# Re-timing of the convolution pipeline: first carry-state steps started during projection, and gather, factor and gate steps re-slotted on the Vector, Tensor and GpSimd queues

A Trainium2 kernel in raw Bass, reviewed for correctness before it was run.

## The reference

~~~python
import numpy as np
import jax
import jax.numpy as jnp
def _softmax(x, axis=-1):
    return jax.nn.softmax(x, axis=axis)
def _gelu(x):
    return jax.nn.gelu(x, approximate=True)
def _silu(x):
    return jax.nn.silu(x)
def _sigmoid(x):
    return jax.nn.sigmoid(x)
def _layernorm(x, axis=-1, eps=1e-05):
    m = jnp.mean(x, axis=axis, keepdims=True)
    v = jnp.var(x, axis=axis, keepdims=True)
    return (x - m) / jnp.sqrt(v + eps)
def _scatter_add(tgt, idx, src, axis=0):
    return tgt.at[idx].add(src)
def _segment_sum(src, seg, n):
    return jax.ops.segment_sum(src, seg, n)
kernel_name = 'mk_seq_postln_d1_jaxref_r4_444ed0'
def setup_inputs(seed: int=0):
    np.random.seed(seed)
    _w = jnp.asarray
    def _L0_attn_setup():
        import jax, jax.numpy as jnp
        import numpy as np
        STAGES = 3
        CAUSAL = True
        def sine_positional_encoding(T, D, dtype=jnp.float32):
            pos = jnp.arange(T, dtype=dtype)[:, None]
            i = jnp.arange(D)[None, :]
            angle = pos / jnp.power(jnp.asarray(10000.0, dtype), (2 * (i // 2)).astype(dtype) / D)
            return jnp.where(i % 2 == 0, jnp.sin(angle), jnp.cos(angle))
        key = jax.random.key(seed)
        kX, kWp, kbp, kWf, kbf = jax.random.split(key, 5)
        B, T, D = (4, 1024, 256)
        X = jax.random.normal(kX, (B, T, D), dtype=jnp.float32)
        Wp = jax.random.normal(kWp, (D, (STAGES + 1) * D), dtype=jnp.float32) / np.sqrt(D)
        bp = jnp.zeros(((STAGES + 1) * D,), dtype=jnp.float32)
        Wf = jax.random.normal(kWf, (D, STAGES * D), dtype=jnp.float32) / np.sqrt(D)
        bf = jnp.zeros((STAGES * D,), dtype=jnp.float32)
        return {'X': X, 'Wp': Wp, 'bp': bp, 'Wf': Wf, 'bf': bf}
    _L0_attn_in = _L0_attn_setup()
    def _L0_ffn_setup():
        import jax, jax.numpy as jnp
        import numpy as np
        DIM = 256
        HIDDEN = 768
        SCALE = 1.0 / 127.0
        def _dequant(w_int, dtype):
            return w_int.astype(dtype) * jnp.asarray(SCALE, dtype)
        key = jax.random.key(seed)
        k_x, k_g, k_u, k_d = jax.random.split(key, 4)
        x = jax.random.normal(k_x, (4, 512, DIM), dtype=jnp.float32)
        w_gate = jax.random.randint(k_g, (HIDDEN, DIM), -127, 128, dtype=jnp.int32)
        w_up = jax.random.randint(k_u, (HIDDEN, DIM), -127, 128, dtype=jnp.int32)
        w_down = jax.random.randint(k_d, (DIM, HIDDEN), -127, 128, dtype=jnp.int32)
        return {'x': x, 'w_gate': w_gate, 'w_up': w_up, 'w_down': w_down}
    _L0_ffn_in = _L0_ffn_setup()
    _d = {'L0_attn_X': _L0_attn_in['X'], 'L0_attn_Wp': _L0_attn_in['Wp'], 'L0_attn_bp': _L0_attn_in['bp'], 'L0_attn_Wf': _L0_attn_in['Wf'], 'L0_attn_bf': _L0_attn_in['bf'], 'L0_ffn_w_gate': _L0_ffn_in['w_gate'], 'L0_ffn_w_up': _L0_ffn_in['w_up'], 'L0_ffn_w_down': _L0_ffn_in['w_down']}
    _x0 = _d['L0_attn_X']
    _d['L0_attn_X'] = jax.random.normal(jax.random.fold_in(jax.random.key(seed), 1), (4, 2048, 256), dtype=_x0.dtype)
    del _x0
    return _d
def reference(L0_attn_X, L0_attn_Wp, L0_attn_bp, L0_attn_Wf, L0_attn_bf, L0_ffn_w_gate, L0_ffn_w_up, L0_ffn_w_down):
    def _L0_attn_ref(X, Wp, bp, Wf, bf):
        import jax, jax.numpy as jnp
        import numpy as np
        STAGES = 3
        CAUSAL = True
        def sine_positional_encoding(T, D, dtype=jnp.float32):
            pos = jnp.arange(T, dtype=dtype)[:, None]
            i = jnp.arange(D)[None, :]
            angle = pos / jnp.power(jnp.asarray(10000.0, dtype), (2 * (i // 2)).astype(dtype) / D)
            return jnp.where(i % 2 == 0, jnp.sin(angle), jnp.cos(angle))
        B, T, D = X.shape
        xp = (jnp.einsum('btd,de->bte', X, Wp) + bp).reshape(B, T, STAGES + 1, D)
        pos = sine_positional_encoding(T, D, X.dtype)
        f = (pos @ Wf + bf).reshape(T, STAGES, D)
        if CAUSAL:
            xp = jnp.concatenate([xp, jnp.zeros_like(xp)], axis=1)
            f = jnp.concatenate([f, jnp.zeros_like(f)], axis=0)
        L = xp.shape[1]
        F = jnp.fft.rfft(f, axis=0)
        y = xp[:, :, 0, :]
        for i in range(STAGES):
            conv = jnp.fft.irfft(jnp.fft.rfft(y, axis=1) * F[None, :, i, :], n=L, axis=1)
            y = conv * xp[:, :, i + 1, :]
        return y[:, :T, :] if CAUSAL else y
    def _L0_ffn_ref(x, w_gate, w_up, w_down):
        import jax, jax.numpy as jnp
        import numpy as np
        DIM = 256
        HIDDEN = 768
        SCALE = 1.0 / 127.0
        def _dequant(w_int, dtype):
            return w_int.astype(dtype) * jnp.asarray(SCALE, dtype)
        wg = _dequant(w_gate, x.dtype)
        wu = _dequant(w_up, x.dtype)
        wd = _dequant(w_down, x.dtype)
        gate = jnp.einsum('bsd,hd->bsh', x, wg)
        up = jnp.einsum('bsd,hd->bsh', x, wu)
        h = jax.nn.silu(gate) * up
        return jnp.einsum('bsh,dh->bsd', h, wd)
    x = L0_attn_X
    x = _layernorm(x + _L0_attn_ref(x, L0_attn_Wp, L0_attn_bp, L0_attn_Wf, L0_attn_bf), axis=-1)
    x = _layernorm(x + _L0_ffn_ref(x, L0_ffn_w_gate, L0_ffn_w_up, L0_ffn_w_down), axis=-1)
    return x
_drawn_inputs = setup_inputs
def setup_inputs(seed=0):
    import zlib
    import numpy as np
    out = dict(_drawn_inputs(seed))
    spreads = {'L0_attn_bp': (0.0, 0.1), 'L0_attn_bf': (0.0, 0.1)}
    factors = {}
    for name, (base, spread) in spreads.items():
        noise = np.random.default_rng([zlib.crc32(name.encode()), seed]).standard_normal(out[name].shape)
        drawn = base * np.exp(spread * noise) if base else spread * noise
        out[name] = jnp.asarray(drawn.astype(out[name].dtype))
    for name, factor in factors.items():
        out[name] = (out[name] * factor).astype(out[name].dtype)
    return out
~~~

## The kernel before

This version passed the check below.

Parts that the change does not touch are left out, as marked.

~~~python
from contextlib import ExitStack
import numpy as np
import concourse.bass as bass
from concourse import mybir
F32 = mybir.dt.float32
F16 = mybir.dt.float16
I32 = mybir.dt.int32
F32R = mybir.dt.float32r
ALU = mybir.AluOpType
ACT = mybir.ActivationFunctionType
P = 128
NB, T, D = 4, 2048, 256
NS = 3
NA = T // P
NG, CG = 4, 64
W = NB * CG
KEEP = 47
NF = P // 2
NU = NS * NG
NE = NA - 1
NQ, CQ = 8, 8
QW = CQ * NB
NSUB, CS = 4, 16
NPAIR = NA // 2
NGATE = NPAIR + 1
TSLOT = 3
XTS = 3
XSS = 4
PBK = 4
KT = D // P
NL = 2 * P
HID = 768
HM = HID // P
NTOK = NB * P
NSEG = 8
EPS = 1e-5
XS = 2.0 ** 10
HS = 2.0 ** -2
QS = 1.0 / 127.0
def program(nc, XT, X, WP, BP, WF, BFC, BFR, POSR, CM, CB, EF, EI, ONES, IDENT, WGT, WUT, WDT, OUT):
    fscr_ap = nc.dram_tensor("filter_rows", [NS * D, NL * 2], F16).ap()
    gate_ap = nc.dram_tensor("gates", [NS, NA, P, NG * W], F32).ap()
    with ExitStack() as ctx:
        def sb(name, shape, dt=F32, scope=ctx):
            return scope.enter_context(nc.sbuf_tensor(name, shape, dt))
        def sem(name):
            return ctx.enter_context(nc.semaphore(name))
# ... lines 48 to 51 left out
        bank = [ctx.enter_context(nc.psum_tensor(f"bank{i}", [P, 512], F32)) for i in range(8)]
# ... lines 53 to 77 left out
        wfx = sb("wfx", [P, NU, 2, CG])
        bfr = sb("bfr", [P, NS * D])
        prod = sb("prod", [P, 3, 2, W])
        xt = sb("xt", [P, XTS, KT, NB, P])
# ... lines 82 to 92 left out
        xs = sb("xs", [P, XSS, 2, KT, P], F32R)
        bp = sb("bp", [P, (NS + 1) * D])
        posr = sb("posr", [P, 2, 2, P])
        bfc = sb("bfc", [P, NS * D // P])
        cb = sb("cb", [P, 2])
        cm = sb("cm", [P, 2, P])
        wf = sb("wf", [P, 2, NS * D])
        st0 = sb("st0", [P, 2, NG, W])
        yh0 = sb("yh0", [P, NA, W], F16)
# ... lines 102 to 105 left out
        with nc.sbuf_tensor("wps", [P, 2, KT, (NS + 1) * D], F32R) as wps:
# ... lines 107 to 115 left out
        st = (st0, toep[:, 2].rearrange("p c l -> p (c l)").bitcast(F32).rearrange("p (s g w) -> p s g w", s=2, g=NG))
        frow = yl0[:].rearrange("p a w -> p (a w)")[:, 0:NS * D // P * NL * 2].rearrange("p (m l h) -> p m l h", h=2, l=NL)
        ftmp = yh1[:].rearrange("p a w -> p (a w)").bitcast(F32)[:, 0:NS * D]
        b_state, b_out, b_y, b_norm = bank[1], bank[4:6], bank[6], bank[7]
        b_proj = bank[2:6]
# ... lines 121 to 133 left out
        f_stored = sem("f_stored")
        wfx_ready = sem("wfx_ready")
        xt_in = [sem(f"xt_in{k}") for k in range(XTS)]
        x0_in = [sem(f"x0_in{b}") for b in range(NB)]
# ... lines 138 to 197 left out
        NT = NA * NB
# ... lines 199 to 221 left out
        with nc.Block() as block:
# ... lines 223 to 345 left out
            def _(pe):
                def project(n):
# ... lines 348 to 358 left out
                    mm.then_inc(proj_done, 1)
                def state(u, k):
                    n = u * NE + k
                    e0 = k if turned(u // NG) else NA - 1 - k
                    if k == 0:
# ... lines 364 to 366 left out
                    for q, (e, v) in enumerate(((0, yh), (0, yl), (1, yh))):
                        mm = pe.matmul(b_state[:, 0:W], ef[:, e0, e, :], v[u % 2][:, k, :],
                                       start=(k == 0 and q == 0), stop=(k == NE - 1 and q == 2), skip_group_check=True)
                    mm.then_inc(st_done, 1)
                def toeplitz(u, q, part):
# ... lines 372 to 396 left out
                def readout(u, a):
                    n = u * NE + a - 1
                    m = u * NPAIR + (a - 1) // 2
                    e0 = NA - 1 - a if turned(u // NG) else a
                    half = (a - 1) % 2
# ... lines 402 to 411 left out
                        for b in range(NB):
                            mm = pe.transpose(b_t[t][:, b * P:(b + 1) * P], x1n[:, 0, b, t * P:(t + 1) * P], ident[:])
                        mm.then_inc(tr_done, 1)
                def ffn_up(k, m, wt, dst):
                    if k == 0:
                        pe.wait_ge(xh_ready, KT)
                        pe.wait_ge(xl_ready, KT)
                    else:
                        pe.wait_ge(xh_in[k % 2], turns(k))
                        pe.wait_ge(xl_in[k % 2], turns(k))
                    for t in range(KT):
                        for v in (xh, xl):
                            mm = pe.matmul(dst[:, :], wt[:, t, m * P:(m + 1) * P], v[:, k % 2, :, t, :],
                                           start=(t == 0 and v is xh), stop=(t == KT - 1 and v is xl))
                    return mm
                def gate_part(k, m):
                    if m >= 2 or k >= 1:
                        pe.wait_ge(sg_ready, k * HM + m - 1)
                    ffn_up(k, m, wg, b_g[m % 2]).then_inc(g_done, 1)
                def up_part(k, m):
                    if m >= 2 or k >= 1:
                        pe.wait_ge(hf_ready, k * HM + m - 1)
                    ffn_up(k, m, wu, b_u[m % 2]).then_inc(u_done, 1)
                def down(k):
                    pe.wait_ge(hh_ready, k * HM + HM)
                    pe.wait_ge(hl_ready, k * HM + HM)
                    pe.wait_ge(zz_ready, k * 2 + 1)
                    for b in range(NB):
                        for m in range(HM):
                            for h in (hh, hl):
                                mm = pe.matmul(b_d[b // 2][:, (b % 2) * D:(b % 2 + 1) * D],
                                               h[:, k % 2, m, b * P:(b + 1) * P], wd[:, m, :],
                                               start=(m == 0 and h is hh), stop=(m == HM - 1 and h is hl))
                        if b % 2:
                            mm.then_inc(d_done, 1)
                def down_last(k):
                    pe.wait_ge(zz_ready, k * 2 + 1)
                    for m in range(HM):
                        pe.wait_ge(hh_ready, k * HM + m + 1)
                        if m < HM - 1:
                            pe.wait_ge(hl_ready, k * HM + m + 1)
                        else:
                            pe.wait_ge(hl_last, 1)
                        for b in range(NB):
                            for h in (hh, hl):
                                mm = pe.matmul(b_d[b // 2][:, (b % 2) * D:(b % 2 + 1) * D],
                                               h[:, k % 2, m, b * P:(b + 1) * P], wd[:, m, :],
                                               start=(m == 0 and h is hh and b % 2 == 0),
                                               stop=(m == HM - 1 and h is hl), skip_group_check=True)
                            if m == HM - 1 and b % 2:
                                mm.then_inc(d_done, 1)
                for n in range(NT):
                    project(n)
                    if n == 5:
                        pe.wait_ge(s_wf, 48)
                        for m in range(6):
                            for h in range(2):
                                mm = pe.matmul(bank[m // 3][:, m % 3 * P:(m % 3 + 1) * P], wf[:, h, m * P:(m + 1) * P],
                                               posr[:, turned(m // 2), h, :], start=(h == 0), stop=(h == 1))
                            mm.then_inc(f_done, 1)
                    if 14 <= n < 14 + NS:
                        i = n - 14
                        pe.wait_ge(s_cm, 48)
                        pe.wait_ge(f_tmp, 6)
                        for h in range(2):
                            mm = pe.matmul(c_bank[i][:, 0:D], cm[:, h, :], wf[:, h, i * D:(i + 1) * D],
                                           start=(h == 0), stop=(h == 1))
                        mm.then_inc(c_done, 1)
                pe.wait_ge(wp_lo, 3)
                pe.wait_ge(s_ones, 16)
                pe.wait_ge(s_tab, 64)
                pe.wait_ge(wfx_ready, 4 * NS)
                for n in range(NT):
                    project(NT + n)
                    if n == 6:
                        norm(0)
                    if n == 9:
                        pe.wait_ge(norm_sum, 1)
                        norm(1)
                    if n % 6 == 0 and 2 <= n // 6 <= NQ + 1:
                        toeplitz(0, n // 6 - 2, 0)
                        toeplitz(0, n // 6 - 2, 1)
                for u in range(NU + 1):
                    for k in range(NA):
                        if k == 0 and 1 <= u < NU:
                            toeplitz(u, NQ - 1, 1)
                        if k == 1 and u < NU:
                            state(u, 1)
                        if u + 1 < NU:
                            if k % 2:
                                toeplitz(u + 1, k // 2, 0)
                            elif k:
                                toeplitz(u + 1, k // 2 - 1, 1)
                        if k == 1 and u + 2 < NU:
                            pe.wait_ge(norm_sum, u + 2)
                            norm(u + 2)
                        if k == 10 and u == NU - 1:
                            pe.wait_ge(id_in, 16)
                            pe.wait_ge(toep_out, NU * NQ)
                            transposes()
                        if u < NU and k < NE and k != 1:
                            state(u, k)
                        if k >= 2 and u < NU:
                            readout(u, k - 1)
                        if k == NA - 1 and u == NU - 1:
                            readout(u, NA - 1)
                        if k == 14 and u == NU - 1:
                            pe.wait_ge(w_cast, 6)
                            pe.wait_ge(norm_sum, NU)
                            gate_part(0, 0)
                        if k == NA - 1 and u == NU - 1:
                            up_part(0, 0)
                            gate_part(0, 1)
                            pe.wait_ge(mult_done, NU * NE)
                            up_part(0, 1)
                        if k == 0 and 1 <= u < NU:
                            readout(u - 1, NA - 1)
                for k in range(NA):
                    for m in range(HM):
                        if m >= 2 or k >= 1:
                            gate_part(k, m)
                            up_part(k, m)
                        if m == 2:
                            if k >= 1:
                                if k == 1:
                                    pe.wait_ge(z_done, NU * NPAIR)
                                down(k - 1)
                down_last(NA - 1)
            @block.scalar
            def _(act):
                def split(n):
                    m, b = n // NB, n % NB
                    if m == 0:
                        act.wait_ge(x0_in[b], 16)
                    elif b == 0:
                        act.wait_ge(xt_in[m % XTS], (m // XTS + (m % XTS > 0)) * 16)
                    if n >= XSS:
                        act.wait_ge(proj_done, n - XSS + 1)
                    src = xt[:, m % XTS][:, :, b, ::-1] if n < NT else xt[:, m % XTS][:, :, b, :]
                    nc.scalar.activation(xs[:, n % XSS, 0], src, ACT.Copy).then_inc(x_hi, 1)
                def weights(ks, cols):
                    nc.scalar.activation(wps[:, 0, ks, cols], wp[:, ks, cols], ACT.Copy).then_inc(wp_hi, 1)
                def first_square(i):
                    s, g = i // NG, i % NG
                    act.wait_ge(proj_used, NB * (2 * s + 2))
                    if i:
                        act.wait_ge(sq_done, i)
                    nc.scalar.activation(junk, y[:, g, 2 * s:2 * s + 2, :], ACT.Square,
                                         accum_out=nrm[:, g, s:s + 1]).then_inc(sq_done, 1)
                def high(u, q):
                    if q == 0:
                        act.wait_ge(scale_ready, u + 1)
                        if u >= 2:
                            act.wait_ge(st_done, (u - 1) * NE)
                    if u * NQ + q >= 1:
                        act.wait_ge(yl_ready, u * NQ + q)
                    cols = slice(q * QW, (q + 1) * QW)
                    nc.scalar.activation(b_y[:, :].rearrange("p (a w) -> p a w", w=QW), y[:, u % NG, :, cols], ACT.Copy,
                                         scale=scale(u)).then_inc(ys_ready, 1)
                    nc.scalar.activation(yh[u % 2][:, :, cols], y[:, u % NG, :, cols], ACT.Copy,
                                         scale=scale(u)).then_inc(yh_ready, 1)
                def evacuate(u, q):
                    m = u * NQ + q
                    act.wait_ge(toep_done, m + 1)
                    nc.scalar.activation(
                        y[:, u % NG, :, q * QW:(q + 1) * QW].rearrange("p a (c b) -> p c a b", b=NB),
                        b_toep(u, q)[:, :].rearrange("p (c a b) -> p c a b", c=CQ, b=NB), ACT.Copy,
                        scale=unscale(u)).then_inc(toep_out, 1)
                def square(u, s):
                    act.wait_ge(gated, u * NGATE + s + 2)
                    nc.scalar.activation(gate[:, 2 * s:2 * s + 2], y[:, u % NG, 2 * s:2 * s + 2], ACT.Square,
                                         accum_out=nrm[:, u % NG, s:s + 1]).then_inc(sq_done, 1)
                def cast(e):
                    act.wait_ge(w_in[e % 4], (e // 4 + 1) * 16)
                    nc.scalar.activation(wq[:, e // 2, e % 2 * HID:(e % 2 + 1) * HID], wi[:, e % 4], ACT.Copy).then_inc(
                        w_cast, 1)
                def split_first():
                    act.wait_ge(tr_done, KT)
                    for t in range(KT):
                        nc.scalar.activation(xh[:, 0, :, t, :], b_t[t][:, :].rearrange("p (b n) -> p b n", b=NB), ACT.Copy,
                                             scale=XS).then_inc(xh_ready, 1)
                def split_x(k):
                    act.wait_ge(x1n_ready, k * NB + NB)
# ... lines 595 to 597 left out
                def silu(k, m):
                    act.wait_ge(g_done, k * HM + m + 1)
                    if m >= 3 or k >= 1:
                        act.wait_ge(hf_ready, k * HM + m - 2)
                    nc.scalar.activation(sg[:, m % 3, :], b_g[m % 2][:, :], ACT.Silu, scale=QS / XS).then_inc(sg_ready, 1)
# ... lines 603 to 621 left out
                for n in range(NT):
# ... lines 623 to 647 left out
                    if n % 2 == 1 and n >= 13:
                        first_square((n - 13) // 2)
                act.wait_ge(wfx_ready, 4 * NS)
                act.wait_ge(f_done, 6)
                for n in range(NT):
# ... lines 653 to 715 left out
            def _(dve):
# ... lines 717 to 720 left out
                def collect(n):
# ... lines 722 to 735 left out
                    else:
                        nc.vector.tensor_tensor(
                            st[s].rearrange("p s g (c b) -> p (s g c) b", b=NB)[:, :, b],
                            src[:, :], bp[:, 2 * D:4 * D], ALU.add).then_inc(proj_used, 1)
                def factors(u):
                    dve.wait_ge(norm_done, u + 1)
                    nc.vector.tensor_reduce(total[:], b_norm[:, 0:NSEG], mybir.AxisListType.X,
# ... lines 743 to 750 left out
                    nc.vector.tensor_scalar(iscl[:, k:k + 1], ebits[:], float(1 << 23), float(55 << 23),
                                            ALU.mult, ALU.add).then_inc(scale_ready, 1)
                def multiply(u, k):
                    n = u * NE + k
                    dve.wait_ge(st_done, n + 1)
                    if n >= 3:
# ... lines 757 to 761 left out
                def coefficients(i):
# ... lines 763 to 765 left out
                    for r in range(2):
                        rows = slice(r * NF, (r + 1) * NF)
                        for half in (slice(0, NF), slice(NF, P)):
                            nc.vector.scalar_tensor_tensor(
# ... lines 770 to 772 left out
                                in1=c_bank[i][rows, 0:D].rearrange("p (g c) -> p g c", c=CG), op0=ALU.mult,
                                op1=ALU.subtract if r == 1 and turned(i) else ALU.add).then_inc(wfx_ready, 1)
                def gather(u, j):
                    m = u * NPAIR + j
                    a, count = 1 + 2 * j, 2 if j < NPAIR - 1 else 1
                    if j == 0:
                        dve.wait_ge(toep_out, NQ * (u + 1))
                    dve.wait_ge(r_done, u * NE + a - 1 + count)
                    nc.vector.scalar_tensor_tensor(
                        out=y[:, u % NG, a:a + count, :],
# ... lines 783 to 791 left out
                def row_stats(src, slot, count):
                    for b in range(NB):
                        last = nc.vector.bn_stats(bst[:, slot, b, :], src[:, b, :])
                    last.then_inc(stats, 1)
                    dve.wait_ge(stats, count)
                    if count >= 2:
                        dve.wait_ge(rstd, count - 1 if count < 5 or count >= 2 * NA - 2 else count - 2)
                    nc.vector.memset(tick[:, 0:1], 0.0)
                    for b in range(NB):
                        last = nc.vector.bn_aggr(mv[:, slot, b, :], bst[:, slot, b, :])
                    last.then_inc(mean_ready, 1)
                def stats1(k, count):
                    dve.wait_ge(x1_ready, k + 1)
                    row_stats(x1[:, k % 2], 0, count)
                def low_first():
                    for t in range(KT):
                        dve.wait_ge(xh_ready, t + 1)
                        nc.vector.scalar_tensor_tensor(
                            out=xl[:, 0, :, t, :], in0=b_t[t][:, :].rearrange("p (b n) -> p b n", b=NB), scalar=XS,
                            in1=xh[:, 0, :, t, :], op0=ALU.mult, op1=ALU.subtract).then_inc(xl_ready, 1)
                def low_x(k):
                    dve.wait_ge(xhn_ready, k)
                    if k >= 3:
                        dve.wait_ge(xl_in[k % 2], turns(k - 2))
                    nc.vector.scalar_tensor_tensor(out=xln[:, k % 2], in0=x1n[:, k % 3], scalar=XS, in1=xhn[:, k % 2],
                                                   op0=ALU.mult, op1=ALU.subtract).then_inc(xln_ready, 1)
                def product(k, m):
                    dve.wait_ge(u_done, k * HM + m + 1)
                    dve.wait_ge(sg_ready, k * HM + m + 1)
                    if m >= 3 or k >= 1:
                        dve.wait_ge(hl_ready, k * HM + m - 2)
                    nc.vector.scalar_tensor_tensor(out=hf[:, m % 3, :], in0=b_u[m % 2][:, :], scalar=HS * QS / XS,
                                                   in1=sg[:, m % 3, :], op0=ALU.mult, op1=ALU.mult).then_inc(hf_ready, 1)
                def sum2_half(k, h):
                    dve.wait_ge(d_done, k * 2 + h + 1)
                    nc.vector.scalar_tensor_tensor(
                        out=(zz if k < NA - 1 else zl)[:, 2 * h:2 * h + 2, :], in0=b_d[h][:, :].rearrange("p (b c) -> p b c", b=2),
                        scalar=QS / HS, in1=x1n[:, k % 3, 2 * h:2 * h + 2, :], op0=ALU.mult,
                        op1=ALU.add).then_inc(zz_ready, 1)
                def sum2(k):
                    dve.wait_ge(oo_ready, k * NB + 1)
                    for h in range(2):
                        sum2_half(k, h)
                def stats2(k, count):
                    dve.wait_ge(zz_ready, k * 2 + 2 + 1)
                    row_stats(zz, 1, count)
                nc.vector.memset(minus[:], -1.0)
                nc.vector.memset(epst[:], EPS)
                nc.vector.memset(mhalf[:], -0.5).then_inc(const_ready, 1)
                dve.sem_inc(zz_ready, 1)
                dve.sem_inc(oo_ready, 1)
                for m in range(0, 6, 4):
                    nc.vector.memset(frow[:, m:m + 2, 0:P - 1, :], 0.0)
                    nc.vector.memset(frow[:, m:m + 2, NL - 1:NL, :], 0.0)
                nc.vector.memset(frow[:, 2:4, P:NL, :], 0.0).then_inc(f_zero, 1)
                weights(slice(0, 1), slice(0, 512), 1)
                weights(slice(1, 2), slice(0, 512), 2)
                dve.wait_ge(bp_in, 16)
                for n in range(NT):
                    if n == 6:
                        weights(slice(0, 2), slice(512, 1024), 3)
                    collect(n)
                    if n == 5:
                        dve.wait_ge(s_wf, 48)
                        for m in range(6):
                            dve.wait_ge(f_done, m // 3 * 3 + 3)
                            nc.vector.tensor_scalar(ftmp[:, m * P:(m + 1) * P], bank[m // 3][:, m % 3 * P:(m % 3 + 1) * P],
                                                    bfc[:, m:m + 1], None, ALU.add).then_inc(f_tmp, 1)
                    if n == 7:
                        for m in range(6):
                            dve.wait_ge(f_hi, m + 1)
                            nc.vector.tensor_tensor(frow[:, m, taps(m), 1], ftmp[:, m * P:(m + 1) * P],
                                                    frow[:, m, taps(m), 0], ALU.subtract).then_inc(f_rows, 1)
                    if 16 <= n < 16 + NS:
                        coefficients(n - 16)
                dve.wait_ge(f_stored, 16)
                for n in range(NT):
                    collect(NT + n)
                    if n == 6:
                        factors(0)
                    if n == 9:
                        factors(1)
                    if n % 6 == 4 and 1 <= n // 6 <= NQ:
                        low(0, n // 6 - 1)
                dve.wait_ge(x_lo, 2 * NT)
                dve.wait_ge(wfx_ready, 4 * NS)
                for u in range(NU + 1):
                    for k in range(NA):
                        if k == 2 and u + 2 < NU:
                            factors(u + 2)
                        if k <= 1 and u >= 1:
                            gather(u - 1, NPAIR - 2 + k)
                        if k % 2 == 0 and u + 1 < NU:
                            low(u + 1, k // 2)
                        if u < NU and k < NE:
                            multiply(u, k)
                        if k >= 5 and k % 2 and u < NU:
                            gather(u, (k - 5) // 2)
                        if u == NU - 1:
                            if k in (5, 10):
                                stats1(k // 5 - 1, k // 5)
                            if k == 12:
                                low_first()
                for k in range(NA):
                    product(k, 0)
                    if k + 1 < NA:
                        low_x(k + 1)
                    product(k, 1)
                    if k + 2 < NA:
                        stats1(k + 2, count1(k))
                    product(k, 2)
                    if k >= 1:
                        sum2(k - 1)
                    product(k, 3)
                    if 1 <= k < NA - 1:
                        stats2(k - 1, count2(k))
                    product(k, 4)
                    product(k, 5)
                k = NA - 1
                dve.wait_ge(hh_ready, k * HM + HM)
                nc.vector.tensor_tensor(hl[:, k % 2, HM - 1, :], hf[:, (HM - 1) % 3, :], hh[:, k % 2, HM - 1, :],
                                        ALU.subtract).then_inc(hl_last, 1)
                stats2(k - 1, count2(k))
                for h in range(2):
                    sum2_half(k, h)
                    dve.wait_ge(zz_ready, k * 2 + h + 2)
                    for b in (2 * h, 2 * h + 1):
                        last = nc.vector.bn_stats(bst[:, 0, b, :], zl[:, b, :])
                    last.then_inc(stats, 1)
                    dve.wait_ge(stats, 2 * NA + h)
                    nc.vector.memset(tick[:, 0:1], 0.0)
                    for b in (2 * h, 2 * h + 1):
                        last = nc.vector.bn_aggr(mv[:, 0, b, :], bst[:, 0, b, :])
                    last.then_inc(mean_ready, 1)
                dve.wait_ge(rstd, 2 * NA + 1)
                dve.wait_ge(out_done[1], (NA // 2 - 1) * 16)
                nc.vector.tensor_scalar(oo[:, 1, NB - 1, :], zl[:, NB - 1, :], rs[:, 0, NB - 1:NB], nb[:, 0, NB - 1:NB],
                                        ALU.mult, ALU.add).then_inc(oo_last, 1)
            @block.gpsimd
            def _(pool):
                def apply(u, j):
                    a, count = (0, 1) if j == 0 else (2 * j - 1, 2 if j < NPAIR else 1)
                    if j == 0:
                        pool.wait_ge(toep_out, NQ * (u + 1))
                    else:
                        pool.wait_ge(z_done, u * NPAIR + j)
                    if j % 2 == 0 and j < NPAIR:
                        pool.wait_ge(gate_in[j // 2], (u + 1) * 16)
                    nc.gpsimd.tensor_tensor(y[:, u % NG, a:a + count, :], y[:, u % NG, a:a + count, :],
                                            gate[:, a:a + count, :], ALU.mult).then_inc(gated, 1)
                def add(k):
                    pool.wait_ge(xr_in[k % 2], (k // 2 + 1) * 16)
                    add_x(nc.gpsimd, k)
                def root(slot, count, rows=slice(0, NB)):
                    pool.wait_ge(mean_ready, count)
                    nc.gpsimd.tensor_tensor(rs[:, slot, rows], mv[:, slot, rows, 1], epst[:, rows], ALU.add).then_inc(var_ready, 1)
                    nc.gpsimd.tensor_tensor(nb[:, slot, rows], mv[:, slot, rows, 0], minus[:, rows], ALU.mult).then_inc(neg_ready, 1)
                    pool.wait_ge(var_ready, count)
                    nc.gpsimd.tensor_tensor(rs[:, slot, rows], rs[:, slot, rows], mhalf[:, rows], ALU.pow).then_inc(root_ready, 1)
                    pool.wait_ge(root_ready, count)
                    pool.wait_ge(neg_ready, count)
                    nc.gpsimd.tensor_tensor(nb[:, slot, rows], nb[:, slot, rows], rs[:, slot, rows], ALU.mult).then_inc(rstd, 1)
                def low_h(k, m):
                    pool.wait_ge(hh_ready, k * HM + m + 1)
                    nc.gpsimd.tensor_tensor(hl[:, k % 2, m, :], hf[:, m % 3, :], hh[:, k % 2, m, :],
                                            ALU.subtract).then_inc(hl_ready, 1)
                pool.wait_ge(const_ready, 1)
                for n in range(2 * NT):
                    m, b = n // NB, n % NB
                    src = xt[:, m % XTS][:, :, b, ::-1] if n < NT else xt[:, m % XTS][:, :, b, :]
                    pool.wait_ge(x_hi, n + 1)
                    nc.gpsimd.tensor_tensor(xs[:, n % XSS, 1], src, xs[:, n % XSS, 0].bitcast(F32),
                                            ALU.subtract).then_inc(x_lo, 1)
                for u in range(NU + 1):
                    for k in range(NA):
                        if k <= 1 and u >= 1:
                            apply(u - 1, NPAIR - 1 + k)
                        if k == 2 and u < NU:
                            apply(u, 0)
                        if k >= 5 and k % 2 and u < NU:
                            apply(u, (k - 3) // 2)
                        if u == NU - 1 and k in (2, 7, 12):
                            t = k // 5
                            if t == 2:
                                pool.wait_ge(x1n_ready, NB)
                            pool.wait_ge(gated, u * NGATE + (t + 1) // 2 + 1)
                            add(t)
                        if u == NU - 1 and k in (6, 11):
                            root(0, k // 5)
                pool.wait_ge(gated, NU * NGATE)
                for k in range(NA):
                    low_h(k, 0)
                    low_h(k, 1)
                    if k + 2 < NA:
                        pool.wait_ge(x1n_ready, k * NB + 2 * NB)
                        root(0, count1(k))
                    if k + 3 < NA:
                        add(k + 3)
                    low_h(k, 2)
                    low_h(k, 3)
                    if 1 <= k < NA - 1:
                        pool.wait_ge(oo_ready, (k - 1) * NB + 1)
                        root(1, count2(k))
                    low_h(k, 4)
                    if k < NA - 1:
                        low_h(k, 5)
                pool.wait_ge(oo_ready, (NA - 2) * NB + 1)
                root(1, count2(NA - 1))
                root(0, 2 * NA, slice(0, 2))
                root(0, 2 * NA + 1, slice(2, 4))
def tables():
    k = np.arange(P)
    period = np.power(np.float32(10000.0), (2 * k).astype(np.float32) / np.float32(D)).astype(np.float32)
    t = np.arange(T)
    lag_angle = (t[:P, None].astype(np.float32) / period[None, :]).astype(np.float32).astype(np.float64)
    posr = np.stack([np.sin(lag_angle).T, np.cos(lag_angle).T], 1).astype(np.float32)
    rate = 1 / period.astype(np.float64)
    n = NF - KEEP
    even, cheb = (2 * np.arange(n)[::-1] + 1) / (2 * n - 1), np.cos(np.pi * (2 * np.arange(n) + 1) / (4 * n))
    rate_new = np.concatenate([rate[:KEEP], 0.93 * rate[KEEP - 1] * (0.7 * even + 0.3 * cheb / cheb[0])])
    old, new = np.outer(t, rate), np.outer(t, rate_new)
    span = np.concatenate([np.cos(new), np.sin(new)], 1)
    given = np.concatenate([np.sin(old), np.cos(old), np.ones((T, 1))], 1)
    mix = np.linalg.lstsq(span, given, rcond=None)[0]
    cm = mix[:, :2 * P].reshape(P, 2, P).transpose(2, 1, 0).astype(np.float32)
    cb = np.stack([mix[:, -1], np.concatenate([mix[:NF, -1], -mix[NF:, -1]])], 1).astype(np.float32)
    angle = np.outer(t - (T - 1) / 2, rate_new)
    sin, cos = np.sin(angle), np.cos(angle)
    osc = np.concatenate([cos, sin], 1)
    high = osc.astype(np.float16)
    low = (osc - high.astype(np.float64)).astype(np.float16)
    ef = np.stack([high, low], 0).reshape(2, NA, P, P).transpose(2, 1, 0, 3)
    ei = np.stack([np.concatenate([cos, -sin], 1).T, np.concatenate([sin, cos], 1).T], 1).astype(np.float32)
    return np.stack([posr, posr[:, :, ::-1]], 1), cm, cb, np.ascontiguousarray(ef), ei
def kernel(L0_attn_X, L0_attn_Wp, L0_attn_bp, L0_attn_Wf, L0_attn_bf, L0_ffn_w_gate, L0_ffn_w_up, L0_ffn_w_down):
    import concourse.bacc as bacc
    from concourse.bass_utils import run_bass_kernel_spmd
    X = np.asarray(L0_attn_X)
    posr, cm, cb, ef, ei = tables()
    wf = np.asarray(L0_attn_Wf)
    bf = np.asarray(L0_attn_bf)
    cols = np.concatenate([np.arange(i * D, (i + 1) * D) for i in (0, 2, 1, 3)])
    arrays = {
        "XT": X.reshape(NB, NA, P, KT, P).transpose(4, 3, 1, 0, 2),
        "X": X,
        "WP": np.asarray(L0_attn_Wp)[:, cols].reshape(KT, P, (NS + 1) * D).transpose(1, 0, 2),
        "BP": np.asarray(L0_attn_bp)[cols],
        "WF": np.stack([wf[0::2], wf[1::2]], 1),
        "BFC": bf.reshape(NS * D // P, P).T,
        "BFR": bf,
        "POSR": posr, "CM": cm, "CB": cb, "EF": ef, "EI": ei,
        "ONES": np.ones((P, P), np.float32), "IDENT": np.eye(P, dtype=np.float32),
        "WGT": np.asarray(L0_ffn_w_gate).T.reshape(KT, P, HID).transpose(1, 0, 2),
        "WUT": np.asarray(L0_ffn_w_up).T.reshape(KT, P, HID).transpose(1, 0, 2),
        "WDT": np.asarray(L0_ffn_w_down).T.reshape(HM, P, D).transpose(1, 0, 2),
    }
    nc = bacc.Bacc("TRN2", target_bir_lowering=False, num_devices=1, dynamic_dma_scratch_size=1024)
    ins, args = {}, []
    for name, a in arrays.items():
        ins[f"in_{name}"] = np.ascontiguousarray(a)
        args.append(nc.dram_tensor(f"in_{name}", a.shape, mybir.dt.from_np(a.dtype), kind="ExternalInput").ap())
    args.append(nc.dram_tensor("out_x", [NB, T, D], F32, kind="ExternalOutput").ap())
# ... lines 1054 to 1057 left out
~~~

## The change

The change shortens the seam between the second projection pass and the convolution loop by issuing `state(0, 0..2)` and `multiply(0, 0..2)` between the last projections, at n = 57, 59 and 61. It also makes the tail of each unit continue the regular odd-k rhythm. `gather(u - 1, 6)` and `gather(u - 1, 7)` and the matching `apply` calls move from k = 0, 1 to k = 1, 3 of the next unit, the opening `apply(u, 0)` moves to k = 4, and `factors` moves to k = 3. The carry products should then leave the Vector engine sooner, so the Tensor engine waits less.

~~~diff
--- before.py
+++ after.py
@@ -490,13 +490,15 @@
                         norm(1)
                     if n % 6 == 0 and 2 <= n // 6 <= NQ + 1:
                         toeplitz(0, n // 6 - 2, 0)
                         toeplitz(0, n // 6 - 2, 1)
+                    if n in (57, 59, 61):
+                        state(0, (n - 57) // 2)
                 for u in range(NU + 1):
                     for k in range(NA):
                         if k == 0 and 1 <= u < NU:
                             toeplitz(u, NQ - 1, 1)
-                        if k == 1 and u < NU:
+                        if k == 1 and 1 <= u < NU:
                             state(u, 1)
                         if u + 1 < NU:
                             if k % 2:
                                 toeplitz(u + 1, k // 2, 0)
@@ -508,9 +510,9 @@
                         if k == 10 and u == NU - 1:
                             pe.wait_ge(id_in, 16)
                             pe.wait_ge(toep_out, NU * NQ)
                             transposes()
-                        if u < NU and k < NE and k != 1:
+                        if u < NU and k < NE and k != 1 and (u or k >= 3):
                             state(u, k)
                         if k >= 2 and u < NU:
                             readout(u, k - 1)
                         if k == NA - 1 and u == NU - 1:
@@ -872,22 +874,28 @@
                     if n == 9:
                         factors(1)
                     if n % 6 == 4 and 1 <= n // 6 <= NQ:
                         low(0, n // 6 - 1)
+                    if n == 56:
+                        dve.wait_ge(wfx_ready, 4 * NS)
+                    if n in (57, 59, 61):
+                        multiply(0, (n - 57) // 2)
                 dve.wait_ge(x_lo, 2 * NT)
                 dve.wait_ge(wfx_ready, 4 * NS)
                 for u in range(NU + 1):
                     for k in range(NA):
-                        if k == 2 and u + 2 < NU:
-                            factors(u + 2)
-                        if k <= 1 and u >= 1:
+                        if u == NU and k <= 1:
                             gather(u - 1, NPAIR - 2 + k)
+                        if k >= 5 and k % 2 and u < NU:
+                            gather(u, (k - 5) // 2)
                         if k % 2 == 0 and u + 1 < NU:
                             low(u + 1, k // 2)
-                        if u < NU and k < NE:
+                        if u < NU and k < NE and (u or k >= 3):
                             multiply(u, k)
-                        if k >= 5 and k % 2 and u < NU:
-                            gather(u, (k - 5) // 2)
+                        if k in (1, 3) and 1 <= u < NU:
+                            gather(u - 1, NPAIR - 2 + k // 2)
+                        if k == 3 and u + 2 < NU:
+                            factors(u + 2)
                         if u == NU - 1:
                             if k in (5, 10):
                                 stats1(k // 5 - 1, k // 5)
                             if k == 12:
@@ -963,11 +971,13 @@
                     nc.gpsimd.tensor_tensor(xs[:, n % XSS, 1], src, xs[:, n % XSS, 0].bitcast(F32),
                                             ALU.subtract).then_inc(x_lo, 1)
                 for u in range(NU + 1):
                     for k in range(NA):
-                        if k <= 1 and u >= 1:
+                        if u == NU and k <= 1:
                             apply(u - 1, NPAIR - 1 + k)
-                        if k == 2 and u < NU:
+                        if k in (1, 3) and 1 <= u < NU:
+                            apply(u - 1, NPAIR - 1 + k // 2)
+                        if k == 4 and u < NU:
                             apply(u, 0)
                         if k >= 5 and k % 2 and u < NU:
                             apply(u, (k - 3) // 2)
                         if u == NU - 1 and k in (2, 7, 12):
~~~

## The check

The check is the build for the chip, then a run in the instruction-level simulator with its race detector on. The run must end, and the outputs must be finite and agree with the reference within bounds. The ways it can end:

A. it passes
B. a data race: two accesses to the same memory (SBUF, PSUM or DRAM) that nothing orders, a PSUM bank conflict among them
C. a semaphore race: a wait that different increments can meet, or an increment or clear that is not ordered with a wait and can change what the wait sees
D. deadlock or hang: instructions wait on each other for ever, whether the build finds the cycle, the simulator stops, or the run times out
E. NaN or inf turns up in an output or on the way
F. wrong values: finite, but they differ from the reference by more than the check allows
G. a read of memory that was never written or still holds another tile's data, or an access out of bounds
H. the build refuses the kernel: no space, an operand or instruction that the hardware rules do not allow, or a check of the builder such as low-precision accumulation
I. the chip stops the program with an error

## The review, before the run

**GpSimd queue, `gated` (least trusted).** Every visible increment of `gated` comes from `apply`, which this same queue issues, nine per unit (`NGATE = NPAIR + 1 = 9`). Any GpSimd wait on `gated` must therefore be met by applies already issued.

The block `if u == NU - 1 and k in (2, 7, 12)` is unchanged. It executes `pool.wait_ge(gated, u * NGATE + (t + 1) // 2 + 1)` with `t = k // 5`. At u = 11, k = 2, t is 0, so the wait needs 11·9 + 0 + 1 = 100.

- Before the change: `apply(10, 7)` at k = 0 gave 98, `apply(10, 8)` at k = 1 gave 99, and `apply(11, 0)` at k = 2, issued just above the wait, gave 100.
- After the change: units 0 to 9 give 90, and `apply(10, 0..6)` brings the count to 97. `apply(10, 7)` at k = 1 gives 98. `apply(10, 8)` is issued at k = 3 and `apply(11, 0)` at k = 4, both behind the wait.

The queue stands at 98 waiting for 100, and the two missing increments come from its own later instructions. `square` waits for `u * NGATE + s + 2`, which matches an uncredited count, so nothing suggests an initial credit.

The stall then spreads. `add(0)` never runs, so `stats1(0, 1)` on the Vector engine waits for `x1_ready`. The Sync engine's wait ahead of `load_gate(11, 3)` waits for 99.

The other two waits are satisfiable on their own. k = 7 and k = 12 both need 101, which `apply(11, 1)` supplies at k = 5.

**Output ring (`b_out`, two banks).** `readout(u, 1)` at Tensor k = 2 reuses the bank of `gather(u - 1, 6)`, now at Vector k = 1 behind `multiply(u, 1)`. That multiply needs `state(u, 1)` and, through the three-slot `prod`, `readout(u - 1, 14)`, both issued earlier on the Tensor queue. `readout(u, 3)` at k = 4 needs `gather(u - 1, 7)`, at Vector k = 3 behind `multiply(u, 3)`. That needs `state(u, 3)` and, through the three-slot `prod`, `readout(u, 1)`. There is no cycle here.

**Gather ahead of multiply at k ≥ 5.** `gather(u, j)` at k = 2j + 5 needs `readout(u, 2j + 2)`, issued at Tensor k = 2j + 3 on products already made. Safe.

**Factors at k = 3.** `norm(u + 2)` is issued at Tensor k = 1. Its `norm_sum` wait of u + 2 is met by the previous unit's factors. Safe.

**Early states.** `toeplitz(0, 7)` at n = 54 already waits for all of `yh` and `yl` for unit 0, so the operands exist by n = 57. `s_tab` is waited for before this loop. `st_done` still rises in order: states 0, 1, 2, then `(u or k >= 3)` resumes at 3, and the k = 1 special case excludes u = 0. The multiplies mirror this, so there are 15 of each per unit. The three early products fill the three `prod` slots without reuse, and `wfx` is complete.

**PSUM.** `b_state` is bank 1 and `b_proj` is banks 2 to 5, so projection does not collide with the early states. The bank of `b_toep(0, 7)` is not shown. If it is bank 1, `evacuate(0, 7)` must be ordered before `state(0, 0)`, possibly by a wait in the omitted lines. The Trainium skill's PSUM page says two engines on one bank and quadrant at once is an error, so some risk remains.

**Scalar queue order.** The placement of `square(u - 1, 7)` is hidden. If it precedes `high(u + 1, 1)`, the later `gather(u - 1, 7)` would sit behind `low(u + 1, 1)` and close another cycle. That is also a hang.

**Numerics and shapes.** The arithmetic, slices and dtypes are unchanged.

Chances: A 3%, B 5%, C 1%, D 88%, E 0.5%, F 1%, G 0.5%, H 0.5%, I 0.5%.

Forecast: D

## The result

The version deadlocked.

~~~text
DeadlockException: Deadlock detected!
simulate(): machine quiescent with 46 timeline(s) still parked — deadlock:
  core 0 I-11007: parked on SemWait { wait: SyncWait { sync_type: semaphore, id: 163, ant_name: Some("x1_ready"), wait_mode: sem_ge_imm, wait_value: Some(1), wait_reg: None }, receive_overhead_ns: 7 }
  core 0 I-11008: parked on DeviceAcquire { device: Engine { engine: DVE, component: WAIT_STAGE }, role: OTHER, parts: DeviceParts { mask: 65535, mode: 0 } }
  core 0 I-11009: parked on DeviceAcquire { device: Engine { engine: DVE, component: WAIT_STAGE }, role: OTHER, parts: DeviceParts { mask: 65535, mode: 0 } }
  core 0 I-11010: parked on DeviceAcquire { device: Engine { engine: DVE, component: WAIT_STAGE }, role: OTHER, parts: DeviceParts { mask: 65535, mode: 0 } }
  core 0 I-11012: parked on DeviceAcquire { device: Engine { engine: DVE, component: WAIT_STAGE }, role: OTHER, parts: DeviceParts { mask: 65535, mode: 0 } }
  core 0 I-11013: parked on DeviceAcquire { device: Engine { engine: DVE, component: WAIT_STAGE }, role: OTHER, parts: DeviceParts { mask: 65535, mode: 0 } }
  core 0 I-11014: parked on DeviceAcquire { device: Engine { engine: DVE, component: WAIT_STAGE }, role: OTHER, parts: DeviceParts { mask: 65535, mode: 0 } }
  core 0 I-11015: parked on DeviceAcquire { device: Engine { engine: DVE, component: WAIT_STAGE }, role: OTHER, parts: DeviceParts { mask: 65535, mode: 0 } }
  core 0 I-11016: parked on DeviceAcquire { device: Engine { engine: DVE, component: WAIT_STAGE }, role: OTHER, parts: DeviceParts { mask: 65535, mode: 0 } }
  core 0 I-12444: parked on SemWait { wait: SyncWait { sync_type: semaphore, id: 154, ant_name: Some("gated"), wait_mode: sem_ge_imm, wait_value: Some(100), wait_reg: None }, receive_overhead_ns: 8 }
  core 0 I-408: parked on SemWait { wait: SyncWait { sync_type: semaphore, id: 154, ant_name: Some("gated"), wait_mode: sem_ge_imm, wait_value: Some(99), wait_reg: None }, receive_overhead_ns: 0 }
  core 0 I-5488: parked on DeviceAcquire { device: Engine { engine: PE, component: WAIT_STAGE }, role: OTHER, parts: DeviceParts { mask: 65535, mode: 0 } }
  core 0 I-5488: parked on SemWait { wait: SyncWait { sync_type: semaphore, id: 151, ant_name: Some("mult_done"), wait_mode: sem_ge_imm, wait_value: Some(172), wait_reg: None }, receive_overhead_ns: 29 }
  core 0 I-5489: parked on DeviceAcquire { device: Engine { engine: PE, component: WAIT_STAGE }, role: OTHER, parts: DeviceParts { mask: 65535, mode: 0 } }
[cut]
~~~

## The repair

A later version passed the same check. Against the failing version:

~~~diff
--- before.py
+++ after.py
@@ -877,27 +877,27 @@
                         low(0, n // 6 - 1)
                     if n == 56:
                         dve.wait_ge(wfx_ready, 4 * NS)
                     if n in (57, 59, 61):
                         multiply(0, (n - 57) // 2)
                 dve.wait_ge(x_lo, 2 * NT)
                 dve.wait_ge(wfx_ready, 4 * NS)
                 for u in range(NU + 1):
                     for k in range(NA):
-                        if u == NU and k <= 1:
+                        if u >= NU - 1 and k <= 1:
                             gather(u - 1, NPAIR - 2 + k)
                         if k >= 5 and k % 2 and u < NU:
                             gather(u, (k - 5) // 2)
                         if k % 2 == 0 and u + 1 < NU:
                             low(u + 1, k // 2)
                         if u < NU and k < NE and (u or k >= 3):
                             multiply(u, k)
-                        if k in (1, 3) and 1 <= u < NU:
+                        if k in (1, 3) and 1 <= u < NU - 1:
                             gather(u - 1, NPAIR - 2 + k // 2)
                         if k == 3 and u + 2 < NU:
                             factors(u + 2)
                         if u == NU - 1:
                             if k in (5, 10):
                                 stats1(k // 5 - 1, k // 5)
                             if k == 12:
                                 low_first()
                 for k in range(NA):
@@ -966,23 +966,23 @@
                 pool.wait_ge(const_ready, 1)
                 for n in range(2 * NT):
                     m, b = n // NB, n % NB
                     src = xt[:, m % XTS][:, :, b, ::-1] if n < NT else xt[:, m % XTS][:, :, b, :]
                     pool.wait_ge(x_hi, n + 1)
                     nc.gpsimd.tensor_tensor(xs[:, n % XSS, 1], src, xs[:, n % XSS, 0].bitcast(F32),
                                             ALU.subtract).then_inc(x_lo, 1)
                 for u in range(NU + 1):
                     for k in range(NA):
-                        if u == NU and k <= 1:
+                        if u >= NU - 1 and k <= 1:
                             apply(u - 1, NPAIR - 1 + k)
-                        if k in (1, 3) and 1 <= u < NU:
+                        if k in (1, 3) and 1 <= u < NU - 1:
                             apply(u - 1, NPAIR - 1 + k // 2)
-                        if k == 4 and u < NU:
+                        if k == (4 if u < NU - 1 else 2) and u < NU:
                             apply(u, 0)
                         if k >= 5 and k % 2 and u < NU:
                             apply(u, (k - 3) // 2)
                         if u == NU - 1 and k in (2, 7, 12):
                             t = k // 5
                             if t == 2:
                                 pool.wait_ge(x1n_ready, NB)
                             pool.wait_ge(gated, u * NGATE + (t + 1) // 2 + 1)
                             add(t)
~~~

## Which parts matter

Each of these was run through the same check:

- only the part of the repair at lines 886 to 886 (from `if u == NU and k <= 1:`) of the failing version: failed with a data race ("RaceCondition: Single-core race (core 0) / READ(y) without proper synchronization with prior op WRITE(y) which is Pool instruction #231, but this READ is only synchronized with Pool instructions through #223. / Prior Instruction I-12446 :  PL TensorTensor wait:S[z_done]>=87 out=[dt.float32@y_set+11520:[[16384, 128], [1, 512]]] in=[dt.float32@y_set+11520:[[16384, 128], [1, 512]], dt.float32@gate_set+3328:[[4096, 128], [1, 512]]] op=AluOpType.mult  update:S[gated]++1")
- only the part of the repair at lines 894 to 894 (from `if k in (1, 3) and 1 <= u < NU:`) of the failing version: deadlocked, as before
- only the part of the repair at lines 975 to 979 (from `if u == NU and k <= 1:`) of the failing version: passed the check

## Why

**The fault.** On the GpSimd queue the change moves three `apply` calls but leaves unmoved a wait that counts them. At u = NU - 1 = 11 the unchanged block `if u == NU - 1 and k in (2, 7, 12):` runs `pool.wait_ge(gated, u * NGATE + (t + 1) // 2 + 1)`. At k = 2, t is 0, so the wait needs 11·9 + 0 + 1 = 100.

Each `apply` adds one to `gated`, nine per unit. In code order the queue has issued the following by that point:

- Units 0 to 9, all nine each: 90.
- `apply(10, 0)` to `apply(10, 6)` inside unit 10: 97.
- `apply(10, 7)` at u = 11, k = 1: 98.

Then comes the wait for 100. Behind it, on the same queue, stand `apply(10, 8)` at k = 3, which would give 99, and `apply(11, 0)` at k = 4, which would give 100. The waiter precedes both increments it needs, so the queue stops for good. Before the change the same three calls stood at k = 0, 1 and 2, with `apply(u, 0)` just above the wait.

**How the message follows.**

- The `gated` wait with `wait_value: Some(100)` is this wait.
- The `gated` wait for 99 is the Sync queue's, ahead of `load_gate(11, 3)`, 10·9 + 2·3 + 3, and `apply(10, 8)` would have met it.
- `add(0)` follows the stuck wait, so `x1_ready` never reaches 1. `stats1(0, 1)`, at Vector u = 11, k = 5, parks on it.
- The multiplies issued before that point are 11·15 = 165 for units 0 to 10 and six for k = 0 to 5, which makes 171. The 172nd, `multiply(11, 6)`, lies behind `stats1`, so a Tensor wait for `mult_done` 172 parks too.

Unit 11 alone fails, because the block with the wait runs only there.

**The repair.** The edits at lines 975 to 979, run alone, passed. At u = 11 they put `apply(10, 7)` at k = 0, `apply(10, 8)` at k = 1 and `apply(11, 0)` at k = 2, all before the wait, so the count reaches 100.

This is a cure. The wait keeps its value, and that value is the count after `apply(u, (t + 1) // 2)`, the call whose columns include index t. Lowering the number would therefore give up the order between that `apply` and `add(t)`. The body of `add_x` is left out, so what `add` reads is inferred.

The three edited conditions belong together. With only the first two the count at k = 2 is 99, because `apply(11, 0)` still sits at k = 4. With only the third it is again 99, because `apply(10, 8)` still sits at k = 3. The first without the second would issue `apply(10, 7)` and `apply(10, 8)` twice, and the second without the first would drop both. These splits were not run.

The Vector edits at lines 886 and 894 do not remove the fault.

- Line 886 alone raced. The old condition at 894 still stands, so `gather(10, 6)` and `gather(10, 7)` are issued twice. The reported write waits for `z_done` 87 = 10·8 + 7 and starts at offset 11520 = (2·16 + 13)·256. That is `apply(10, 7)` on y slot 2, columns 13 and 14, the columns that `gather(10, 6)` uses. The unordered read fits the second issue of that gather.
- Line 894 alone drops those two gathers from unit 11 and leaves the GpSimd order as it was. It deadlocked.

Together they only move the two gathers back to k = 0 and 1. In the run with only the GpSimd edits, `apply(10, 8)` at k = 1 waits for `gather(10, 7)` at Vector k = 3. That is no cycle, because the Vector queue does not need `add(0)` until k = 5.

The early states and multiplies at n = 57, 59 and 61 stay in the passing versions and have no part in the fault.

**Not settled.** Moving `add(0)` to k = 4 or later instead was not run. The runs do not show what the Vector edits gain.

## On a chip

Yes, it would hang on a chip as well: the GpSimd wait stands ahead of the only visible increments that can meet it, on the same in-order queue. This rests on the code and on the Trainium skill's page "Debugging Trainium Hangs", which names an unsatisfiable set of semaphore waits as a usual cause of a kernel hang; no chip run is shown.

## The review in hindsight

The review named the fault and its letter. The deciding step was to evaluate an unchanged line against the moved calls: "The queue stands at 98 waiting for 100, and the two missing increments come from its own later instructions." Both numbers agree with the tool: a wait for 100 is parked, and a wait for 99 is unmet.

It also foretold the `x1_ready` stall on the Vector engine and the Sync wait for 99. It did not follow the stall to the Tensor queue's `mult_done` wait, which changes nothing.

Two doubts were left open for want of lines: the bank of `b_toep(0, 7)`, and the place of `square(u - 1, 7)` on the Scalar queue. The run with only lines 975 to 979 repaired keeps the early states and the late gathers and passes, so the check finds no fault in either.

## What to carry to other kernels

When calls that increment a semaphore are moved later in an engine's program, list every wait on that semaphore in the same program, unchanged lines included, and recount the increments issued before each one. Do this for the first and last trips separately, because a block guarded by `u == NU - 1` can break while every other trip still works. When a call is moved between two conditions, change both together: the run with one condition edited issued a gather twice and raced.
